# FFN chunk: expert-mask spread products on the tensor engine, and renaming of the split-schedule constants

A Trainium2 kernel in raw Bass, reviewed for correctness before it was run.

## The reference

~~~python
import numpy as np
import jax
import jax.numpy as jnp
def _softmax(x, axis=-1):
    return jax.nn.softmax(x, axis=axis)
def _gelu(x):
    return jax.nn.gelu(x, approximate=True)
def _silu(x):
    return jax.nn.silu(x)
def _sigmoid(x):
    return jax.nn.sigmoid(x)
def _layernorm(x, axis=-1, eps=1e-05):
    m = jnp.mean(x, axis=axis, keepdims=True)
    v = jnp.var(x, axis=axis, keepdims=True)
    return (x - m) / jnp.sqrt(v + eps)
def _scatter_add(tgt, idx, src, axis=0):
    return tgt.at[idx].add(src)
def _segment_sum(src, seg, n):
    return jax.ops.segment_sum(src, seg, n)
kernel_name = 'mk_macaron_d1_jaxref_r8_b83ca2'
def setup_inputs(seed: int=0):
    np.random.seed(seed)
    _w = jnp.asarray
    def _L0_attn_setup():
        import jax, jax.numpy as jnp
        import numpy as np
        MIN_TIMESCALE = 1.0
        MAX_TIMESCALE = 10000.0
        def llama_rope(x):
            B, S, N, H = x.shape
            half = H // 2
            fraction = 2.0 * jnp.arange(0, half, dtype=jnp.float32) / H
            timescale = MIN_TIMESCALE * (MAX_TIMESCALE / MIN_TIMESCALE) ** fraction
            position = jnp.arange(S, dtype=jnp.float32)[None, :, None, None]
            sinusoid = position / timescale[None, None, None, :]
            sin, cos = (jnp.sin(sinusoid), jnp.cos(sinusoid))
            xr = x.astype(jnp.float32).reshape(B, S, N, half, 2)
            x1, x2 = (xr[..., 0], xr[..., 1])
            r1 = x1 * cos - x2 * sin
            r2 = x2 * cos + x1 * sin
            out = jnp.stack((r1, r2), axis=-1).reshape(B, S, N, H)
            return out.astype(x.dtype)
        key = jax.random.key(seed)
        kx, kq, kk, kv, ko = jax.random.split(key, 5)
        B, S, D, N, H = (4, 256, 256, 16, 128)
        x = jax.random.normal(kx, (B, S, D), dtype=jnp.float32)
        wq = jax.random.normal(kq, (D, N, H), dtype=jnp.float32) / np.sqrt(D)
        wk = jax.random.normal(kk, (D, N, H), dtype=jnp.float32) / np.sqrt(D)
        wv = jax.random.normal(kv, (D, N, H), dtype=jnp.float32) / np.sqrt(D)
        wo = jax.random.normal(ko, (N, H, D), dtype=jnp.float32) / np.sqrt(N * H)
        return {'x': x, 'wq': wq, 'wk': wk, 'wv': wv, 'wo': wo}
    _L0_attn_in = _L0_attn_setup()
    def _L0_ffn_setup():
        import jax, jax.numpy as jnp
        import numpy as np
        NUM_EXPERTS = 8
        TOP_K = 2
        LORA_ALPHA = 2.0
        LORA_RANK = 16
        D_MODEL = 256
        D_HIDDEN = 704
        key = jax.random.key(seed)
        ks = jax.random.split(key, 11)
        B, S, D, H, E, R = (2, 128, D_MODEL, D_HIDDEN, NUM_EXPERTS, LORA_RANK)
        sd = 1.0 / np.sqrt(D)
        sh = 1.0 / np.sqrt(H)
        x = jax.random.normal(ks[0], (B, S, D), jnp.float32)
        gate_w = jax.random.normal(ks[1], (E, D), jnp.float32) * sd
        w_up = jax.random.normal(ks[2], (H, D), jnp.float32) * sd
        w_gate = jax.random.normal(ks[3], (H, D), jnp.float32) * sd
        w_down = jax.random.normal(ks[4], (D, H), jnp.float32) * sh
        up_A = jax.random.normal(ks[5], (E, R, D), jnp.float32) * sd
        up_B = jax.random.normal(ks[6], (E, H, R), jnp.float32) * 0.02
        gate_A = jax.random.normal(ks[7], (E, R, D), jnp.float32) * sd
        gate_B = jax.random.normal(ks[8], (E, H, R), jnp.float32) * 0.02
        down_A = jax.random.normal(ks[9], (E, R, H), jnp.float32) * sh
        down_B = jax.random.normal(ks[10], (E, D, R), jnp.float32) * 0.02
        return {'x': x, 'gate_w': gate_w, 'w_up': w_up, 'w_gate': w_gate, 'w_down': w_down, 'up_A': up_A, 'up_B': up_B, 'gate_A': gate_A, 'gate_B': gate_B, 'down_A': down_A, 'down_B': down_B}
    _L0_ffn_in = _L0_ffn_setup()
    _d = {'L0_attn_x': _L0_attn_in['x'], 'L0_attn_wq': _L0_attn_in['wq'], 'L0_attn_wk': _L0_attn_in['wk'], 'L0_attn_wv': _L0_attn_in['wv'], 'L0_attn_wo': _L0_attn_in['wo'], 'L0_ffn_gate_w': _L0_ffn_in['gate_w'], 'L0_ffn_w_up': _L0_ffn_in['w_up'], 'L0_ffn_w_gate': _L0_ffn_in['w_gate'], 'L0_ffn_w_down': _L0_ffn_in['w_down'], 'L0_ffn_up_A': _L0_ffn_in['up_A'], 'L0_ffn_up_B': _L0_ffn_in['up_B'], 'L0_ffn_gate_A': _L0_ffn_in['gate_A'], 'L0_ffn_gate_B': _L0_ffn_in['gate_B'], 'L0_ffn_down_A': _L0_ffn_in['down_A'], 'L0_ffn_down_B': _L0_ffn_in['down_B']}
    _x0 = _d['L0_attn_x']
    _d['L0_attn_x'] = jax.random.normal(jax.random.fold_in(jax.random.key(seed), 1), (2, 1024, 256), dtype=_x0.dtype)
    del _x0
    return _d
def reference(L0_attn_x, L0_attn_wq, L0_attn_wk, L0_attn_wv, L0_attn_wo, L0_ffn_gate_w, L0_ffn_w_up, L0_ffn_w_gate, L0_ffn_w_down, L0_ffn_up_A, L0_ffn_up_B, L0_ffn_gate_A, L0_ffn_gate_B, L0_ffn_down_A, L0_ffn_down_B):
    def _L0_attn_ref(x, wq, wk, wv, wo):
        import jax, jax.numpy as jnp
        import numpy as np
        MIN_TIMESCALE = 1.0
        MAX_TIMESCALE = 10000.0
        def llama_rope(x):
            B, S, N, H = x.shape
            half = H // 2
            fraction = 2.0 * jnp.arange(0, half, dtype=jnp.float32) / H
            timescale = MIN_TIMESCALE * (MAX_TIMESCALE / MIN_TIMESCALE) ** fraction
            position = jnp.arange(S, dtype=jnp.float32)[None, :, None, None]
            sinusoid = position / timescale[None, None, None, :]
            sin, cos = (jnp.sin(sinusoid), jnp.cos(sinusoid))
            xr = x.astype(jnp.float32).reshape(B, S, N, half, 2)
            x1, x2 = (xr[..., 0], xr[..., 1])
            r1 = x1 * cos - x2 * sin
            r2 = x2 * cos + x1 * sin
            out = jnp.stack((r1, r2), axis=-1).reshape(B, S, N, H)
            return out.astype(x.dtype)
        q = jnp.einsum('bsd,dnh->bsnh', x, wq)
        k = jnp.einsum('bsd,dnh->bsnh', x, wk)
        v = jnp.einsum('bsd,dnh->bsnh', x, wv)
        q = llama_rope(q)
        k = llama_rope(k)
        head_dim = q.shape[-1]
        q = q / jnp.sqrt(jnp.asarray(head_dim, q.dtype))
        S = q.shape[1]
        logits = jnp.einsum('bqnh,bknh->bnqk', q, k)
        causal = jnp.tril(jnp.ones((S, S), dtype=bool))
        logits = jnp.where(causal[None, None, :, :], logits, jnp.asarray(-1e+30, logits.dtype))
        probs = jax.nn.softmax(logits.astype(jnp.float32), axis=-1).astype(v.dtype)
        attn = jnp.einsum('bnqk,bknh->bqnh', probs, v)
        return jnp.einsum('bqnh,nhd->bqd', attn, wo)
    def _L0_ffn_ref(x, gate_w, w_up, w_gate, w_down, up_A, up_B, gate_A, gate_B, down_A, down_B):
        import jax, jax.numpy as jnp
        import numpy as np
        NUM_EXPERTS = 8
        TOP_K = 2
        LORA_ALPHA = 2.0
        LORA_RANK = 16
        D_MODEL = 256
        D_HIDDEN = 704
        B, S, D = x.shape
        H = w_up.shape[0]
        gate_logits = jnp.einsum('bsd,ed->bse', x, gate_w)
        topw, sel = jax.lax.top_k(gate_logits, TOP_K)
        topw = jax.nn.softmax(topw.astype(jnp.float32), axis=1).astype(x.dtype)
        xt = x.reshape(-1, D)
        wf = topw.reshape(-1, TOP_K)
        sf = sel.reshape(-1, TOP_K)
        base_up = xt @ w_up.T
        base_gate = xt @ w_gate.T
        mixed_h = jnp.zeros((xt.shape[0], H), x.dtype)
        lora_down = jnp.zeros_like(xt)
        for e in range(NUM_EXPERTS):
            c = jnp.sum(jnp.where(sf == e, wf, 0.0), axis=1)
            lo_up = LORA_ALPHA * (xt @ up_A[e].T @ up_B[e].T)
            lo_gate = LORA_ALPHA * (xt @ gate_A[e].T @ gate_B[e].T)
            h_e = jax.nn.silu(base_up + lo_up) * (base_gate + lo_gate)
            ch = c[:, None] * h_e
            mixed_h = mixed_h + ch
            lora_down = lora_down + LORA_ALPHA * (ch @ down_A[e].T @ down_B[e].T)
        out = mixed_h @ w_down.T + lora_down
        return out.reshape(B, S, D)
    x = L0_attn_x
    x = x + 0.5 * _L0_ffn_ref(_layernorm(x, axis=-1), L0_ffn_gate_w, L0_ffn_w_up, L0_ffn_w_gate, L0_ffn_w_down, L0_ffn_up_A, L0_ffn_up_B, L0_ffn_gate_A, L0_ffn_gate_B, L0_ffn_down_A, L0_ffn_down_B)
    x = x + _L0_attn_ref(_layernorm(x, axis=-1), L0_attn_wq, L0_attn_wk, L0_attn_wv, L0_attn_wo)
    x = x + 0.5 * _L0_ffn_ref(_layernorm(x, axis=-1), L0_ffn_gate_w, L0_ffn_w_up, L0_ffn_w_gate, L0_ffn_w_down, L0_ffn_up_A, L0_ffn_up_B, L0_ffn_gate_A, L0_ffn_gate_B, L0_ffn_down_A, L0_ffn_down_B)
    return x
_drawn_inputs = setup_inputs
def setup_inputs(seed=0):
    import zlib
    import numpy as np
    out = dict(_drawn_inputs(seed))
    spreads = {}
    factors = {'L0_ffn_gate_w': 8.0,
     'L0_ffn_w_up': 8.0,
     'L0_ffn_w_gate': 8.0,
     'L0_ffn_w_down': 7.872,
     'L0_ffn_up_A': 8.0,
     'L0_ffn_up_B': 8.0,
     'L0_ffn_gate_A': 8.0,
     'L0_ffn_gate_B': 8.0,
     'L0_ffn_down_A': 8.0,
     'L0_ffn_down_B': 8.0}
    for name, (base, spread) in spreads.items():
        noise = np.random.default_rng([zlib.crc32(name.encode()), seed]).standard_normal(out[name].shape)
        drawn = base * np.exp(spread * noise) if base else spread * noise
        out[name] = jnp.asarray(drawn.astype(out[name].dtype))
    for name, factor in factors.items():
        out[name] = (out[name] * factor).astype(out[name].dtype)
    return out
~~~

## The kernel before

This version passed the check below.

Parts that the change does not touch are left out, as marked.

~~~python
from contextlib import ExitStack
import numpy as np
import concourse.bass as bass
from concourse import mybir
ALU = mybir.AluOpType
ACT = mybir.ActivationFunctionType
AX = mybir.AxisListType
F32 = mybir.dt.float32
F32R = mybir.dt.float32r
BF16 = mybir.dt.bfloat16
U32 = mybir.dt.uint32
I32 = mybir.dt.int32
ds = bass.ds
P = 128
BATCH, SEQ, D = 2, 1024, 256
TOKENS = BATCH * SEQ
TILES = TOKENS // P
SEQ_TILES = SEQ // P
KT = D // P
CHUNK = 512
CHUNKS = TOKENS // CHUNK
CT = CHUNK // P
HEADS, HD = 16, 128
PAIRS = HEADS // 2
EXPERTS, RANK, HIDDEN = 8, 16, 704
ER = EXPERTS * RANK
FULL = HIDDEN // P
TAIL = HIDDEN - FULL * P
HT = FULL + 1
ALPHA = 2.0
EPS = 1e-5
SCALE = 1.0 / float(np.sqrt(np.float32(HD)))
MASKED = -1e30
HUGE = 3.0e38
BASE_TILES = 2 * FULL + 1
LORA_TILES = 2 * FULL + 2
OFF_A = 0
OFF_ROUTE = OFF_A + KT * 2 * ER
OFF_BASE = OFF_ROUTE + KT * EXPERTS
OFF_LORA = OFF_BASE + KT * BASE_TILES * P
OFF_DOWN_A = OFF_LORA + LORA_TILES * P
OFF_DOWN = OFF_DOWN_A + HT * ER
OFF_DOWN_B = OFF_DOWN + HT * D
FFN_COLS = OFF_DOWN_B + D
EARLY_SPLITS = 6
PIECES = 5
PIECE = FFN_COLS // PIECES
SPLITS = 2 * PIECES
SPLIT = FFN_COLS // SPLITS
assert SPLIT * SPLITS == FFN_COLS
MASK_ROWS = 4 * EXPERTS
ROUTE_CHAIN, ROUTE_MAX, ROUTE_SHIFTED, ROUTE_SUMMED = 12, 6, 7, 8
EX_M1, EX_CM1, EX_M2, EX_CM2, EX_C1, EX_C2 = range(6)
EX_COLS = 6 * P
BU, BG, L0, L1, D1, D2, OUT0, OUT1 = range(8)
SPREAD_BANKS = [BU, D1, D2, BU, D1, D2]
LN_BANKS = [(BU, BG), (L0, L1), (D1, D2), (OUT0, OUT1)]
LOGIT_BANKS = [BU, BG, D2, BU]
TURNED_BANKS = [D1, D1, D1, OUT0]
T_BANK, PV_BANK = 4, 6
MISC_BANKS = [1, 3, 7, 3, 7, 7, 7, 7]
UNITS = 4
STEPS = UNITS * SEQ_TILES
T_LAG, PV_LAG, OUT_LAG = 2, 5, 8
ROPE_LAG = 2
SPLITS_AT = {"o": 7, "v": 17, "k": 21, "q": 23}
DRAIN_STEPS = OUT_LAG + 1
EARLY_NORMS = 3
STATS_AT, STATS_STEP = [-11, -6, 6], [1, 1, 0]
NORM_AT, TURN_AT = [-1, 2, 7], [2, 3, 8]
SPLIT_AT, DRAIN_SPLITS = 3, 5
GROUPS_AT = [0, 1, 2, 3, 4, 6, 8, 10]
UNIT_GROUPS = 12
KINDS = ["v", "k", "q", "o"]
RAW_OF = {"k": 0, "q": 1, "v": 2, "o": 2}
def tile_groups(i):
    first = 1 - i % 2
    out = []
    while first <= i + 1 - i % 2:
        n = min(4, i + 2 - i % 2 - first)
        out.append((first, n))
        first += n
    return out
def build(nc, x_in, ffn_w, expand_w, attn_w, rope_w, out):
    with ExitStack() as ctx:
        def sem(name):
            return ctx.enter_context(nc.semaphore(name))
        def sbuf(stack, name, shape, dt=F32):
            return stack.enter_context(nc.sbuf_tensor(name, shape, dt))
        x_sb = sbuf(ctx, "x_sb", [P, TILES, D])
        xnT_h = sbuf(ctx, "xnT_h", [P, KT, TOKENS], F32R)
        xnT_l = sbuf(ctx, "xnT_l", [P, KT, TOKENS], F32R)
        ident = sbuf(ctx, "ident", [P, P])
        causal = sbuf(ctx, "causal", [P, SEQ], BF16)
        stats = sbuf(ctx, "stats", [P, 2, CT, 6])
        mean_var = sbuf(ctx, "mean_var", [P, 2, CT, 2])
        var_eps = sbuf(ctx, "var_eps", [P, 2, CT])
        rstd = sbuf(ctx, "rstd", [P, 2, CT])
        minus_half = sbuf(ctx, "minus_half", [P, CT])
        table_scratch = sbuf(ctx, "table_scratch", [P, 1])
        ps = ctx.enter_context(nc.psum_tensor("ps", [P, 8, 512], F32))
        with ExitStack() as st:
            w_in = sbuf(st, "w_in", [P, FFN_COLS])
        with ExitStack() as st:
# ... lines 105 to 108 left out
            w_h = sbuf(st, "w_h", [P, FFN_COLS], F32R)
            expand = sbuf(st, "expand", [P, 6, P], F32R)
            cm = sbuf(st, "cm", [P, TILES, MASK_ROWS])
            cm_pad = sbuf(st, "cm_pad", [P, CT, P])
            maskT_h = sbuf(st, "maskT_h", [P, CHUNK], F32R)
            maskT_l = sbuf(st, "maskT_l", [P, CHUNK], F32R)
            um_h = sbuf(st, "um_h", [P, 4, CHUNK], F32R)
            um_l = sbuf(st, "um_l", [P, 4, CHUNK], F32R)
# ... lines 117 to 183 left out
        mask_turned = sem("mask_turned")
        mask_high = sem("mask_high")
        mask_ready = sem("mask_ready")
        low_rank = sem("low_rank")
        spread_done = sem("spread_done")
        spread_kept = sem("spread_kept")
        um_raw = sem("um_raw")
# ... lines 191 to 264 left out
        def w_a(w, kt, gate):
            at = OFF_A + kt * 2 * ER + gate * ER
            return w[:, at:at + ER]
        def w_route(w, kt):
            at = OFF_ROUTE + kt * EXPERTS
            return w[:, at:at + P]
        def w_base(w, kt, tile):
            at = OFF_BASE + (kt * BASE_TILES + tile) * P
            return w[:, at:at + P]
        def w_lora(w, tile):
            at = OFF_LORA + tile * P
            return w[:, at:at + P]
        def w_down_a(w, m):
            at = OFF_DOWN_A + m * ER
            return w[:, at:at + ER]
        def w_down(w, m):
            at = OFF_DOWN + m * D
            return w[:, at:at + D]
        def w_down_b(w):
            return w[:, OFF_DOWN_B:OFF_DOWN_B + D]
# ... lines 285 to 340 left out
        def _(sp):
            def load_ffn():
                for n in range(PIECES):
                    at = slice(n * PIECE, (n + 1) * PIECE)
                    sp.dma_start(w_in[:, at], ffn_w[:, at]).then_inc(w_loaded[n], 16)
                sp.dma_start(expand_raw[:], expand_w).then_inc(expand_loaded, 16)
            def load(p, kind):
                sp.dma_start(w_raw[RAW_OF[kind]][:], attn_w[p, KINDS.index(kind)]).then_inc(wa_loaded[kind], 16)
            def load_pair(p):
                for kind, last, count in (("k", "k", p), ("q", "q", p), ("v", "o", p), ("o", "v", p + 1)):
                    sp.wait_ge(wa_ready[last], count)
                    sp.nop(nofuse=True)
                    load(p, kind)
            x_view = x_in.rearrange("(c t p) d -> c p t d", t=CT, p=P)
# ... lines 355 to 377 left out
        def _(pool):
# ... lines 379 to 387 left out
            def layer_norm(n, k=0):
                pool.wait_ge(ln_var, n + 1)
                pool.tensor_tensor(rstd[:, k], var_eps[:, k], minus_half[:], ALU.pow).then_inc(ln_rstd, 1)
            def split_ffn(f, n):
                pool.wait_ge(w_high, SPLITS * f + n + 1)
                at = slice(n * SPLIT, (n + 1) * SPLIT)
                low(pool, w_l[:, at], w_in[:, at], w_h[:, at]).then_inc(w_ready, 1)
            def router(f):
                pool.wait_ge(route_chain, ROUTE_CHAIN * f + ROUTE_MAX)
# ... lines 397 to 401 left out
            def ffn_chunk(g, c, f, first):
# ... lines 403 to 405 left out
                for m in range(HT):
                    rows = P if m < FULL else TAIL
                    for j in range(2 if m < FULL else 1):
                        if j == 1:
                            pool.wait_ge(hid_done, 12 * g + 2 * m + 2)
# ... lines 411 to 418 left out
                        if f == 0 and not first and (m, j) == (3, 0):
                            layer_norm(c + 3)
                    if m < FULL:
                        pool.wait_ge(mixed_high, 6 * g + m + 1)
                        low(pool, mixed_l[:, m % 2], mixed[:], mixed_h[:, m % 2]).then_inc(mixed_ready, 1)
            def ffn(f):
                if f == 0:
                    for c in range(CHUNKS):
                        layer_norm(c, c % 2)
                        if c == CHUNKS - 2:
                            split_ffn(f, 0)
                else:
                    layer_norm(2 * CHUNKS + EARLY_NORMS, EARLY_NORMS % 2)
                    pool.wait_ge(y_added, 8 * PAIRS)
                pool.iota(expert_i[:], pattern=[[1, EXPERTS]], base=0, channel_multiplier=0).then_inc(route_whole, 1)
                for n in range(1 if f == 0 else DRAIN_SPLITS, EARLY_SPLITS):
                    split_ffn(f, n)
                router(f)
                for n in range(EARLY_SPLITS, SPLITS):
                    split_ffn(f, n)
                ffn_chunk(4 * f, 0, f, True)
                if f == 0:
                    ffn_chunk(1, 1, f, False)
                with pool.Fori(2 - f, CHUNKS) as c:
                    ffn_chunk(c + 4 * f, c, f, False)
            def rope_sin(index, ch):
                pool.wait_ge(proj_swapped, index + 1)
                need(pool, proj_rot, index)
                pool.tensor_tensor(rot_sin[:], swapped[:], rope[:, 1, 512 * ch:512 * ch + 512], ALU.mult)\
                    .then_inc(proj_sin, 1)
            def attention(p, first, last):
                for t in range(STEPS + (DRAIN_STEPS if last else 0)):
                    q, s = tile_at(p, t - 1)
                    if s < STEPS and not (first and t == 0):
                        n = P * (s % SEQ_TILES + 1)
                        pool.wait_ge(inv_done, STEPS * q + s + 1)
                        pool.nop(nofuse=True)
                        pool.tensor_scalar(probs[s % 4][:, 0:n], probs[s % 4][:, 0:n], inv_sum[:, s % 4:s % 4 + 1], 1.0,
                                           ALU.mult, ALU.mult).then_inc(probs_ready, 1)
                    side = side_work(p, t, first, last)
                    if side and side[0] == "proj":
                        rope_sin(side[2], side[3] // 2)
                    turn = rotation_to_end(p, t, first, last)
                    if turn:
                        rope_low_part(pool, turn[2], turn[1], turn[3])
                    if last:
                        for c in range(EARLY_NORMS):
                            if t == STEPS + STATS_AT[c] + CT * STATS_STEP[c] + 1:
                                layer_norm(2 * CHUNKS + c, c % 2)
                        if 0 <= t - STEPS - SPLIT_AT - 1 < DRAIN_SPLITS:
                            split_ffn(1, t - STEPS - SPLIT_AT - 1)
            ffn(0)
            pool.wait_ge(rope_loaded, 16)
            for k in range(4):
                rope_sin(k, k // 2)
                if k == 1:
                    layer_norm(2 * CHUNKS - 1)
            for i in range(2):
                pool.memset(pT_h[i][:, 0, 0:P].bitcast(F32), 0.0)
                last_zero = pool.memset(pT_l[i][:, 0, 0:P].bitcast(F32), 0.0)
            last_zero.then_inc(zeroed, 1)
            attention(0, True, False)
            with pool.Fori(1, PAIRS - 1) as p:
                attention(p, False, False)
            attention(PAIRS - 1, False, True)
            ffn(1)
        @block.scalar
        def _(act):
            def split_ffn(f, n):
                act.wait_ge(w_loaded[n // 2], 16 * (f + 1))
                at = slice(n * SPLIT, (n + 1) * SPLIT)
                act.activation(w_h[:, at], w_in[:, at], ACT.Copy).then_inc(w_high, 1)
            def keep_logits(f, c):
                act.wait_ge(logitsT_done, 4 * f + c + 1)
                act.activation(logitsT(c), ps[0:EXPERTS, LOGIT_BANKS[c], :], ACT.Copy).then_inc(logitsT_kept, 1)
            def layer_norm_high(n, c, banks=(OUT0, OUT1)):
                for kt in range(KT):
                    act.wait_ge(xn_turned, KT * n + (kt + 1))
                    act.activation(xnT_h[:, kt, chunk_cols(c)], ps[:, banks[kt], :], ACT.Copy)\
                        .then_inc(xn_high, 1)
            def ffn_chunk(g, c, f, first, turns=False):
                if turns:
                    layer_norm_high(c + 2, c - 2, (D1, D2))
                act.wait_ge(mask_turned, g + 1)
                act.activation(maskT_h[:], ps[:, BU, :], ACT.Copy).then_inc(mask_high, 1)
                for e in range(EX_C2 + 1):
                    act.wait_ge(spread_done, 6 * g + e + 1)
                    act.activation(spread[:, e], ps[:, SPREAD_BANKS[e], :], ACT.Copy).then_inc(spread_kept, 1)
                    for s in ((), (), (), (0,), (1, 2), (3,))[e]:
                        act.wait_ge(um_raw, 4 * g + s + 1)
                        act.activation(um_h[:, s], (up_act, hid)[s % 2][:, s // 2], ACT.Copy).then_inc(um_high, 1)
                for m in range(HT):
                    rows = P if m < FULL else TAIL
                    act.wait_ge(base_done, 11 * g + (2 * m + 1 if m > 0 else 2))
                    if m >= 2:
# ... lines 514 to 526 left out
                act.wait_ge(mixed_used, g + 1)
                act.activation(mixed_h[0:TAIL, FULL % 2], mixed[0:TAIL], ACT.Copy).then_inc(mixed_high, 1)
                act.wait_ge(dm_raw, g + 1)
                act.activation(dm_h[:], base_gate[:, 0], ACT.Copy).then_inc(dm_high, 1)
            def ffn(f):
                if f == 0:
                    for c in range(CHUNKS):
                        layer_norm_high(c, c, LN_BANKS[c])
                        for n in range(2 * c, 2 * c + 2):
                            split_ffn(f, n)
                        if c > 0:
                            keep_logits(f, c - 1)
                else:
                    layer_norm_high(2 * CHUNKS + EARLY_NORMS - 1, EARLY_NORMS - 1, LN_BANKS[EARLY_NORMS - 1])
                    act.wait_ge(y_added, 8 * PAIRS)
                    for c in range(EARLY_NORMS):
                        keep_logits(f, c)
                    for n in range(DRAIN_SPLITS, EARLY_SPLITS):
                        split_ffn(f, n)
                    layer_norm_high(2 * CHUNKS + EARLY_NORMS, EARLY_NORMS, LN_BANKS[EARLY_NORMS])
                keep_logits(f, CHUNKS - 1)
                for n in range(2 * CHUNKS if f == 0 else EARLY_SPLITS, SPLITS):
                    split_ffn(f, n)
                act.wait_ge(expand_loaded, 16 * (f + 1))
                act.activation(expand[:].rearrange("p a b -> p (a b)"), expand_raw[:], ACT.Copy).then_inc(expand_ready, 1)
                act.wait_ge(route_chain, ROUTE_CHAIN * f + ROUTE_SHIFTED)
                act.activation(route[:], route[:], ACT.Exp).then_inc(route_exp, 1)
                act.activation(table_scratch[:], minus_half[:, 0:1], ACT.Silu)
                ffn_chunk(4 * f, 0, f, True)
                if f == 0:
                    ffn_chunk(1, 1, f, False)
# ... lines 558 to 585 left out
            def attention(p, first, last):
                for t in range(STEPS + (DRAIN_STEPS if last else 0)):
# ... lines 588 to 597 left out
                                           ACT.Copy).then_inc(pT_high, 1)
                    turn = rotation_to_end(p, t, first, last)
                    if turn:
                        rope_high(turn[2], turn[1], turn[3])
                    chunk = chunk_of_step(p, t, PV_LAG + 1, first)
                    if chunk:
                        u, c, index, _, _ = chunk
                        dst = oA_h[:, 256 * c:256 * c + 256] if u % 2 == 0 else oB_h[:, c % 2]
                        act.wait_ge(pv_done, index + 1)
                        act.activation(dst, ps[:, PV_BANK, 0:256], ACT.Copy).then_inc(o_high, 1)
                    side = side_work(p, t, first, last)
                    if side and side[0] == "v":
                        value_high(side[2], side[1], side[3], misc_bank(t))
                    if t < STEPS:
                        view, a, n = score_view(t % 2, t % SEQ_TILES)
                        act.wait_ge(max_done, STEPS * p + t + 1)
                        if not (first and t < 4):
                            act.wait_ge(turned, groups_through(*tile_at(p, t - 4)))
                        act.activation(probs[t % 4][:, 0:a * n].rearrange("p (a n) -> p a n", a=a), view, ACT.Exp,
                                       bias=neg_max[:, t % 4:t % 4 + 1], scale=-1.0,
                                       accum_out=row_sum[:, t % 4:t % 4 + 1]).then_inc(exp_done, 1)
                    if first and t < 2:
                        rope_high(2 + t, 0, 2 + t)
                    if first and t == 0:
                        layer_norm_high(2 * CHUNKS - 1, CHUNKS - 1)
                    if side and side[0] == "proj":
                        swap_halves(side[2], misc_bank(t))
                    for kind, at in SPLITS_AT.items():
                        if t == at and (kind == "o" or not last):
                            split_pair(kind, p + (kind != "o"))
                    if last:
                        for c in range(EARLY_NORMS):
                            if t == STEPS + TURN_AT[c] + 1:
                                layer_norm_high(2 * CHUNKS + c, c, LN_BANKS[c])
                        if 0 <= t - STEPS - SPLIT_AT < DRAIN_SPLITS:
                            if t == STEPS + SPLIT_AT:
                                act.wait_ge(scores_done, STEPS * PAIRS)
                            split_ffn(1, t - STEPS - SPLIT_AT)
            ffn(0)
            act.activation(table_scratch[:], minus_half[:, 0:1], ACT.Exp)
            act.wait_ge(out_done, 2 * CHUNKS)
            for kind in "kq":
                split_pair(kind, 0)
            swap_halves(0, 0)
            swap_halves(1, 1)
            split_pair("v", 0)
            rope_high(0, 0, 0)
            rope_high(1, 0, 1)
            swap_halves(2, 2)
            swap_halves(3, 3)
            attention(0, True, False)
            with act.Fori(1, PAIRS - 1) as p:
                attention(p, False, False)
            attention(PAIRS - 1, False, True)
            ffn(1)
        @block.vector
        def _(dve):
            def layer_norm_stats(n, c, k=0):
                for tt in range(CT):
                    tile_stats(c, tt, k, tt == CT - 1)
                aggregate(n, k)
            def tile_stats(c, tt, k, is_last):
                ins = dve.bn_stats(stats[:, k, tt, :], x_sb[:, ds(CT * c + tt, 1), :].rearrange("p a d -> p (a d)"))
                if is_last:
                    ins.then_inc(ln_stats, 1)
            def aggregate(n, k):
                dve.wait_ge(ln_stats, n + 1)
                dve.nop(nofuse=True)
                for tt in range(CT):
                    ins = dve.bn_aggr(mean_var[:, k, tt, :], stats[:, k, tt, :])
# ... lines 668 to 743 left out
            def norm_before(g, c, m, j):
                if m == 2:
                    if j == 0:
                        dve.wait_ge(x_updated, 2 * g)
                        dve.nop(nofuse=True)
                    for tt in (2 * j, 2 * j + 1):
                        tile_stats(c - 1, tt, 0, tt == CT - 1)
# ... lines 751 to 754 left out
            def ffn_chunk(g, c, f, first, turns=False):
                need(dve, mask_turned, g)
                dve.tensor_copy(cm_pad[:, :, 0:MASK_ROWS], cm[:, ds(CT * c, CT), :]).then_inc(cm_padded, 1)
                if turns:
                    layer_norm_low(c + 2, c - 2, (D1, D2))
                dve.wait_ge(mask_high, g + 1)
                low(dve, maskT_l[:], ps[:, BU, :], maskT_h[:]).then_inc(mask_ready, 1)
                dve.wait_ge(low_rank, 2 * g + 2)
                for s in range(4):
# ... lines 764 to 769 left out
                def weigh_base_gate(g, m, j):
                    rows = P if m < FULL else TAIL
                    if m < FULL:
                        src, c_j = ps[:, BG, :], spread[:, EX_C1 + j]
                    else:
# ... lines 775 to 778 left out
                for m in range(HT):
                    rows = P if m < FULL else TAIL
                    dve.wait_ge(base_done, 11 * g + min(2 * m + 2, 11))
                    weigh_base_gate(g, m, 0)
# ... lines 783 to 785 left out
                    for j in range(2):
                        if m < FULL:
                            up_src, gate_src, n = ps[:, L0, :], ps[:, L1, :], 22 * g + 4 * m + 2 * j + 1
                        else:
                            up_src, gate_src, n = ps[0:TAIL, L0 + j, :], ps[TAIL:2 * TAIL, L0 + j, :], 22 * g + 21 + j
                        dve.wait_ge(lora_done, n)
                        dve.tensor_tensor(up_act[0:rows, j], up_src, base_up[0:rows, m % 2], ALU.add).then_inc(up_summed, 1)
                        if m < FULL:
                            dve.wait_ge(lora_done, n + 1)
                        dve.wait_ge(base_gate_kept, 12 * g + 2 * m + j + 1)
# ... lines 796 to 808 left out
                        if f == 0 and not first:
                            norm_before(g, c, m, j)
                    if m == FULL:
                        dve.wait_ge(mixed_ready, 5 * g + 5)
                        dve.wait_ge(hid_done, 12 * g + 12)
# ... lines 814 to 819 left out
                for j in range(2):
                    ins = dve.tensor_tensor(base_gate[:, j], ps[:, D1 + j, :], spread[:, (EX_M1, EX_M2)[j]], ALU.mult)
                ins.then_inc(dm_parts, 1)
                dve.wait_ge(dm_parts, g + 1)
# ... lines 824 to 826 left out
            def ffn(f):
# ... lines 828 to 839 left out
                else:
                    dve.wait_ge(y_added, 8 * PAIRS)
                    dve.nop(nofuse=True)
                    last = 2 * CHUNKS + EARLY_NORMS
                    layer_norm_stats(last, EARLY_NORMS, EARLY_NORMS % 2)
# ... lines 845 to 848 left out
                router(f)
                ffn_chunk(4 * f, 0, f, True)
                if f == 0:
                    ffn_chunk(1, 1, f, False)
# ... lines 853 to 880 left out
            def norm_early(n, c, d):
                k = c % 2
                if d == STATS_AT[c]:
                    dve.wait_ge(y_added, 8 * PAIRS - (6, 4, 2)[c])
                    dve.nop(nofuse=True)
                for tt in range(CT):
                    if d == STATS_AT[c] + tt * STATS_STEP[c]:
# ... lines 888 to 899 left out
            def attention(p, first, last):
                for t in range(STEPS + (DRAIN_STEPS if last else 0)):
# ... lines 902 to 913 left out
                    if t < STEPS:
                        view, a, n = score_view(t % 2, t % SEQ_TILES)
                        dve.wait_ge(scores_done, STEPS * p + t + 1)
                        dve.nop(nofuse=True)
                        dve.tensor_tensor_reduce(out=view, in0=view,
                                                 in1=causal[:, SEQ - a * n:].rearrange("p (a n) -> p a n", a=a),
# ... lines 920 to 924 left out
                    if first and t == 0:
                        layer_norm_low(2 * CHUNKS - 1, CHUNKS - 1)
                    tile = tile_of_step(p, t, T_LAG + 1, first)
                    if tile:
                        q, s = tile
                        i = s % SEQ_TILES
                        half = P * (i % 2)
                        for n, (slot, count) in enumerate(tile_groups(i)):
                            dve.wait_ge(pT_high, groups_before(q, s) + n + 1)
                            bank = T_BANK + (GROUPS_AT[i] + n) % 2
                            low(dve, pT_l[i // 2 % 2][:, slot:slot + count, half:half + P],
                                ps[:, bank, 0:P * count].rearrange("p (a b) -> p a b", a=count),
                                pT_h[i // 2 % 2][:, slot:slot + count, half:half + P]).then_inc(pT_ready, 1)
                    side = side_work(p, t, first, last)
                    if side and side[0] == "proj":
                        rope_cos(side[2], side[3], misc_bank(t))
                    elif side:
                        value_low(side[2], side[1], side[3], misc_bank(t))
                    chunk = chunk_of_step(p, t, PV_LAG + 1, first)
                    if chunk:
                        u, c, index, _, _ = chunk
                        h, l = ((oA_h[:, 256 * c:256 * c + 256], oA_l[:, 256 * c:256 * c + 256]) if u % 2 == 0
                                else (oB_h[:, c % 2], oB_l[:, c % 2]))
                        dve.wait_ge(o_high, index + 1)
                        low(dve, l, ps[:, PV_BANK, 0:256], h).then_inc(o_ready, 1)
                    if t % 2 == 0:
                        invert_sum(p, t, first)
                    for kind, at in SPLITS_AT.items():
                        if t == at + 1 and (kind == "o" or not last):
                            split_pair(kind, p + (kind != "o"))
                    if last:
                        for c in range(EARLY_NORMS):
                            norm_early(2 * CHUNKS + c, c, t - STEPS)
            ffn(0)
            for kind in "kq":
                split_pair(kind, 0)
            dve.wait_ge(rope_loaded, 16)
            rope_cos(0, 0, 0)
            rope_cos(1, 1, 1)
            dve.wait_ge(x_updated, 2 * CHUNKS)
            layer_norm_stats(2 * CHUNKS - 1, CHUNKS - 1)
            rope_sum(0, 0)
            rope_low_part(dve, 0, 0, 0)
            rope_sum(1, 1)
            rope_cos(2, 2, 2)
            rope_low_part(dve, 1, 0, 1)
            rope_cos(3, 3, 3)
            split_pair("v", 0)
            layer_norm(2 * CHUNKS - 1, CHUNKS - 1, dst=xn_last)
            attention(0, True, False)
            with dve.Fori(1, PAIRS - 1) as p:
                attention(p, False, False)
            attention(PAIRS - 1, False, True)
            ffn(1)
        @block.tensor
        def _(pe):
# ... lines 981 to 1004 left out
            def turn_logits(f, chunks):
                for c in chunks:
                    pe.wait_ge(logitsT_kept, 4 * f + c + 1)
                    for tt in range(CT):
                        at = EXPERTS * (CT * c + tt)
                        ins = pe.transpose(ps[:, TURNED_BANKS[c], at:at + EXPERTS], logitsT(c)[:, P * tt:P * tt + P],
                                           ident[0:EXPERTS, 0:EXPERTS])
                ins.then_inc(logits_ready, 1)
            def down_b(g):
                pe.wait_ge(dm_ready, g + 1)
                for tt in range(CT):
                    cols = slice(P * tt, P * tt + P)
                    ins = product(ps[:, OUT0 + tt // 2, D * (tt % 2):D * (tt % 2) + D], (dm_h[:, cols], dm_l[:, cols]),
                                  (w_down_b(w_h), w_down_b(w_l)), False, True, skip=True)
                    if tt % 2 == 1:
                        ins.then_inc(out_done, 1)
# ... lines 1021 to 1026 left out
                                      xnT(kt, chunk_cols(c)), kt == 0, kt == KT - 1)
                    ins.then_inc(low_rank, 1)
            def turn_before(n, g):
                pe.wait_ge(dm_parts, g)
                layer_norm(n, xn, (D1, D2))
            def ffn_chunk(g, c, f, first, turns=False):
                cols = chunk_cols(c)
                def base(bank, tile):
                    for kt in range(KT):
                        ins = product(ps[:, bank, :], (w_base(w_h, kt, tile), w_base(w_l, kt, tile)), xnT(kt, cols),
                                      kt == 0, kt == KT - 1)
                    ins.then_inc(base_done, 1)
                if first:
                    base(BG, FULL)
                else:
                    low_rank_products(g, c, (0,))
                    if turns:
                        turn_before(c + 2, g)
                    low_rank_products(g, c, (1,))
                pe.wait_ge(cm_padded, g + 1)
                need(pe, base_up_kept, 6 * g)
                need(pe, base_gate_kept, 12 * g)
                for tt in range(CT):
                    ins = pe.transpose(ps[:, BU, P * tt:P * tt + P], cm_pad[:, tt, :], ident[:])
                ins.then_inc(mask_turned, 1)
                if not first:
                    base(BG, FULL)
                pe.wait_ge(mask_ready, g + 1)
                for e in range(EX_C2 + 1):
                    bank = SPREAD_BANKS[e]
                    if turns and e == 1:
                        pe.wait_ge(xnT_ready, KT * (c + 3))
                    if e >= 3:
                        pe.wait_ge(spread_kept, 6 * g + e - 2)
                    pe.matmul(ps[:, bank, :], expand[:, e], maskT_h[:], start=True, stop=False)
                    pe.matmul(ps[:, bank, :], expand[:, e], maskT_l[:], start=False, stop=True).then_inc(spread_done, 1)
                def lora(bank, tile, s, start=True, stop=True):
                    return product(ps[:, bank, :], (w_lora(w_h, tile), w_lora(w_l, tile)), (um_h[:, s], um_l[:, s]), start, stop)
                def down_a(m, j):
                    if m == FULL and j == 1:
                        pe.wait_ge(tail_ready, 2 * g + 1)
                    else:
                        pe.wait_ge(hid_ready, 11 * g + 2 * m + j + 1)
                    if m == 0 and j == 0:
                        pe.wait_ge(spread_kept, 6 * g + 6)
                    return product(ps[:, D1 + j, :], (w_down_a(w_h, m), w_down_a(w_l, m)),
                                   (hid_h[:, m % 2, j], hid_l[:, m % 2, j]), m == 0, m == HT - 1)
                def down(m):
                    if m < FULL:
                        pe.wait_ge(mixed_ready, 5 * g + m + 1)
                    else:
                        pe.wait_ge(tail_ready, 2 * g + 2)
                    if m == 0:
                        if first:
                            pe.wait_ge(xnT_ready, (2 * f + 1) * KT * CHUNKS)
                        else:
                            pe.wait_ge(x_updated, 2 * g)
                    for tt in range(CT):
                        tok = slice(P * tt, P * tt + P)
                        ins = product(ps[:, OUT0 + tt // 2, D * (tt % 2):D * (tt % 2) + D],
                                      (mixed_h[:, m % 2, tok], mixed_l[:, m % 2, tok]),
                                      (w_down(w_h, m), w_down(w_l, m)), m == 0 and tt % 2 == 0, False, skip=True)
                    return ins
                for m in range(HT):
                    if m == 0:
                        pe.wait_ge(spread_kept, 6 * g + 4)
                    else:
                        pe.wait_ge(base_up_kept, 6 * g + m)
                    if m < FULL:
                        base(BU, m)
                        if m > 0:
                            pe.wait_ge(base_gate_kept, 12 * g + 2 * m)
                            base(BG, FULL + m)
                        elif not first:
                            down_b(g - 1)
                        if m >= 2:
                            down(m - 2)
                        for j in range(2):
# ... lines 1105 to 1115 left out
                            if m > 0 or j > 0:
                                pe.wait_ge(gate_summed, 12 * g + 2 * m + j)
                            lora(L1, FULL + m, 2 * j + 1).then_inc(lora_done, 1)
                            if m > 0:
                                down_a(m - 1, j)
                    else:
                        base(BU, 2 * FULL)
                        for j in range(2):
                            pe.wait_ge((up_summed, gate_summed)[j], 12 * g + 2 * m)
                            lora(L0 + j, 2 * FULL, 2 * j, True, False)
                            lora(L0 + j, 2 * FULL + 1, 2 * j + 1, False, True).then_inc(lora_done, 1)
                            down_a(m - 1, j)
                down(HT - 3).then_inc(mixed_used, 1)
# ... lines 1129 to 1132 left out
            def ffn(f):
# ... lines 1134 to 1149 left out
                low_rank_products(4 * f, 0, (1,))
                pe.wait_ge(w_ready, SPLITS * f + EARLY_SPLITS)
                pe.wait_ge(expand_ready, f + 1)
                ffn_chunk(4 * f, 0, f, True)
                if f == 0:
                    ffn_chunk(1, 1, f, False)
# ... lines 1156 to 1167 left out
            def project(index, u, k, bank):
                kind = "kq"[k % 2]
                h, l = wa_h[kind], wa_l[kind]
                head, b, at = u % 2, u // 2, 512 * (k // 2)
                cols = slice(SEQ * b + at, SEQ * b + at + 512)
                bank_free(bank)
                bank_user[bank] = "proj", index
# ... lines 1175 to 1202 left out
            def scores(p, t, first):
# ... lines 1204 to 1213 left out
                for part_at in range(a):
# ... lines 1215 to 1218 left out
                    ins = product(dst, (qT_h[:, u % 2, rows], qT_l[:, u % 2, rows]),
                                  (kT_h[:, u % 2, keys], kT_l[:, u % 2, keys]), True, True)
                ins.then_inc(scores_done, 1)
            def turn(q, s):
# ... lines 1223 to 1248 left out
            def project_out(b, c, index, q, bank):
# ... lines 1250 to 1253 left out
                for half in range(2):
                    at = slice(256 * c + P * half, 256 * c + P * half + P)
                    for head in range(2):
                        o = ((oA_h[:, at], oA_l[:, at]) if head == 0 else
                             tuple(v[:, c % 2, P * half:P * half + P] for v in (oB_h, oB_l)))
                        ins = product(ps[:, bank, 256 * half:256 * half + 256], o,
# ... lines 1260 to 1341 left out
def kernel(**inputs):
# ... lines 1343 to 1355 left out
    args = [nc.dram_tensor(n, a.shape, mybir.dt.from_np(a.dtype), kind="ExternalInput").ap() for n, a in arrays.items()]
    out = nc.dram_tensor("out", (TOKENS, D), F32, kind="ExternalOutput").ap()
# ... lines 1358 to 1361 left out
~~~

## The change

The two selection masks, `EX_M1` and `EX_M2`, hold only zeros and ones, so their rounded high half is already exact. The change drops the low-half matmul for those two spreads and lets the tensor engine start the first one as soon as `maskT_h` exists. The wait for the low half moves to `EX_CM1`, the first spread that uses it. The schedule constants get distinct names, and an assert records which weight columns the early splits must cover.

~~~diff
--- before.py
+++ after.py
@@ -47,8 +47,9 @@
 PIECE = FFN_COLS // PIECES
 SPLITS = 2 * PIECES
 SPLIT = FFN_COLS // SPLITS
 assert SPLIT * SPLITS == FFN_COLS
+assert OFF_LORA + (FULL + 1) * P <= EARLY_SPLITS * SPLIT
 MASK_ROWS = 4 * EXPERTS
 ROUTE_CHAIN, ROUTE_MAX, ROUTE_SHIFTED, ROUTE_SUMMED = 12, 6, 7, 8
 EX_M1, EX_CM1, EX_M2, EX_CM2, EX_C1, EX_C2 = range(6)
 EX_COLS = 6 * P
@@ -62,14 +63,14 @@
 UNITS = 4
 STEPS = UNITS * SEQ_TILES
 T_LAG, PV_LAG, OUT_LAG = 2, 5, 8
 ROPE_LAG = 2
-SPLITS_AT = {"o": 7, "v": 17, "k": 21, "q": 23}
+PAIR_SPLITS_AT = {"o": 7, "v": 17, "k": 21, "q": 23}
 DRAIN_STEPS = OUT_LAG + 1
 EARLY_NORMS = 3
 STATS_AT, STATS_STEP = [-11, -6, 6], [1, 1, 0]
 NORM_AT, TURN_AT = [-1, 2, 7], [2, 3, 8]
-SPLIT_AT, DRAIN_SPLITS = 3, 5
+DRAIN_SPLIT_AT, DRAIN_SPLITS = 3, 5
 GROUPS_AT = [0, 1, 2, 3, 4, 6, 8, 10]
 UNIT_GROUPS = 12
 KINDS = ["v", "k", "q", "o"]
 RAW_OF = {"k": 0, "q": 1, "v": 2, "o": 2}
@@ -464,10 +465,10 @@
                     if last:
                         for c in range(EARLY_NORMS):
                             if t == STEPS + STATS_AT[c] + CT * STATS_STEP[c] + 1:
                                 layer_norm(2 * CHUNKS + c, c % 2)
-                        if 0 <= t - STEPS - SPLIT_AT - 1 < DRAIN_SPLITS:
-                            split_ffn(1, t - STEPS - SPLIT_AT - 1)
+                        if 0 <= t - STEPS - DRAIN_SPLIT_AT - 1 < DRAIN_SPLITS:
+                            split_ffn(1, t - STEPS - DRAIN_SPLIT_AT - 1)
             ffn(0)
             pool.wait_ge(rope_loaded, 16)
             for k in range(4):
                 rope_sin(k, k // 2)
@@ -621,19 +622,19 @@
                     if first and t == 0:
                         layer_norm_high(2 * CHUNKS - 1, CHUNKS - 1)
                     if side and side[0] == "proj":
                         swap_halves(side[2], misc_bank(t))
-                    for kind, at in SPLITS_AT.items():
+                    for kind, at in PAIR_SPLITS_AT.items():
                         if t == at and (kind == "o" or not last):
                             split_pair(kind, p + (kind != "o"))
                     if last:
                         for c in range(EARLY_NORMS):
                             if t == STEPS + TURN_AT[c] + 1:
                                 layer_norm_high(2 * CHUNKS + c, c, LN_BANKS[c])
-                        if 0 <= t - STEPS - SPLIT_AT < DRAIN_SPLITS:
-                            if t == STEPS + SPLIT_AT:
+                        if 0 <= t - STEPS - DRAIN_SPLIT_AT < DRAIN_SPLITS:
+                            if t == STEPS + DRAIN_SPLIT_AT:
                                 act.wait_ge(scores_done, STEPS * PAIRS)
-                            split_ffn(1, t - STEPS - SPLIT_AT)
+                            split_ffn(1, t - STEPS - DRAIN_SPLIT_AT)
             ffn(0)
             act.activation(table_scratch[:], minus_half[:, 0:1], ACT.Exp)
             act.wait_ge(out_done, 2 * CHUNKS)
             for kind in "kq":
@@ -948,9 +949,9 @@
                         dve.wait_ge(o_high, index + 1)
                         low(dve, l, ps[:, PV_BANK, 0:256], h).then_inc(o_ready, 1)
                     if t % 2 == 0:
                         invert_sum(p, t, first)
-                    for kind, at in SPLITS_AT.items():
+                    for kind, at in PAIR_SPLITS_AT.items():
                         if t == at + 1 and (kind == "o" or not last):
                             split_pair(kind, p + (kind != "o"))
                     if last:
                         for c in range(EARLY_NORMS):
@@ -1050,17 +1051,22 @@
                     ins = pe.transpose(ps[:, BU, P * tt:P * tt + P], cm_pad[:, tt, :], ident[:])
                 ins.then_inc(mask_turned, 1)
                 if not first:
                     base(BG, FULL)
-                pe.wait_ge(mask_ready, g + 1)
+                pe.wait_ge(mask_high, g + 1)
                 for e in range(EX_C2 + 1):
                     bank = SPREAD_BANKS[e]
                     if turns and e == 1:
                         pe.wait_ge(xnT_ready, KT * (c + 3))
                     if e >= 3:
                         pe.wait_ge(spread_kept, 6 * g + e - 2)
-                    pe.matmul(ps[:, bank, :], expand[:, e], maskT_h[:], start=True, stop=False)
-                    pe.matmul(ps[:, bank, :], expand[:, e], maskT_l[:], start=False, stop=True).then_inc(spread_done, 1)
+                    if e in (EX_M1, EX_M2):
+                        pe.matmul(ps[:, bank, :], expand[:, e], maskT_h[:], start=True, stop=True).then_inc(spread_done, 1)
+                    else:
+                        if e == EX_CM1:
+                            pe.wait_ge(mask_ready, g + 1)
+                        pe.matmul(ps[:, bank, :], expand[:, e], maskT_h[:], start=True, stop=False)
+                        pe.matmul(ps[:, bank, :], expand[:, e], maskT_l[:], start=False, stop=True).then_inc(spread_done, 1)
                 def lora(bank, tile, s, start=True, stop=True):
                     return product(ps[:, bank, :], (w_lora(w_h, tile), w_lora(w_l, tile)), (um_h[:, s], um_l[:, s]), start, stop)
                 def down_a(m, j):
                     if m == FULL and j == 1:
~~~

## The check

The check is the build for the chip, then a run in the instruction-level simulator with its race detector on. The run must end, and the outputs must be finite and agree with the reference within bounds. The ways it can end:

A. it passes
B. a data race: two accesses to the same memory (SBUF, PSUM or DRAM) that nothing orders, a PSUM bank conflict among them
C. a semaphore race: a wait that different increments can meet, or an increment or clear that is not ordered with a wait and can change what the wait sees
D. deadlock or hang: instructions wait on each other for ever, whether the build finds the cycle, the simulator stops, or the run times out
E. NaN or inf turns up in an output or on the way
F. wrong values: finite, but they differ from the reference by more than the check allows
G. a read of memory that was never written or still holds another tile's data, or an access out of bounds
H. the build refuses the kernel: no space, an operand or instruction that the hardware rules do not allow, or a check of the builder such as low-precision accumulation
I. the chip stops the program with an error

## The review, before the run

**Least trusted place: the earlier start of spread 0, and bank BU.**

The old line `pe.wait_ge(mask_ready, g + 1)` guarded two things. It said that `maskT_l` was written, and it said that DVE had finished reading the transposed mask in PSUM.

The chain on BU in chunk g is as follows.
- PE transposes `cm_pad` into `ps[:, BU, ...]` and increments `mask_turned`.
- ACT waits `mask_turned >= g + 1`, copies `ps[:, BU, :]` to `maskT_h`, and increments `mask_high`.
- DVE waits `mask_high >= g + 1`, then runs `low(dve, maskT_l[:], ps[:, BU, :], maskT_h[:])`, which reads all of BU again and increments `mask_ready`.
- PE runs spread e = 0 into `SPREAD_BANKS[0]`, which is BU, with `start=True`.

After the change PE enters spread 0 on `pe.wait_ge(mask_high, g + 1)`. That is the same event that releases DVE's read of BU. The new `pe.wait_ge(mask_ready, g + 1)` comes at e == `EX_CM1` = 1, after the spread 0 matmul has been issued.

For g = 0, `mask_high` reaching 1 releases both engines. PE then overwrites 128 partitions by 512 columns of BU while DVE subtracts `maskT_h` from the same words.

Other orderings were looked for.
- With `first`, `base(BG, FULL)` ran earlier, so PE goes straight from the transposes to the wait and then to the matmul.
- Without `first`, `base(BG, FULL)` runs between. It only delays PE and waits on nothing that DVE does after its `low`.
- `need(pe, base_up_kept, 6 * g)` and `need(pe, base_gate_kept, 12 * g)` precede the transposes and concern the previous chunk.
- `spread_kept` is waited on only from e = 3.
- In DVE program order `low` comes directly after `mask_high`, and no increment from it reaches PE before `mask_ready`.

The read and the write are therefore unordered in every chunk of both FFNs. The Trainium skill's PSUM page says a tensor-engine write meeting another engine's access in the same bank and quadrant is a collision, with wrong data for the reader. If the matmul wins, `maskT_l` becomes the spread mask minus `maskT_h`, which would also corrupt the CM and C spreads. The race detector should report the overlap first.

**Checked and found safe**
- `maskT_h`: ACT writes it before `mask_high`, and PE waits for that. The next chunk's overwrite waits `mask_turned`, which PE increments after its earlier spreads, in order.
- `maskT_l`: first read by PE at e = 1, behind `mask_ready`. DVE's next write follows the next `mask_high`, which is behind PE's spreads.
- `spread_done`: each branch increments once per e, so six per chunk. ACT waits `6 * g + e + 1`, which still matches.
- Banks at e >= 3: `6 * g + e - 2` gives `6g+1` for BU, so spread 0 has been kept before reuse. D1 and D2 follow the same pattern.
- Accumulation: the single matmul has `start=True, stop=True`; the others keep their start/stop pairs.
- Deadlock: `mask_ready` depends on `mask_high`, then `mask_turned`, and never on a spread. No cycle appears.
- Numerics: a 0/1 mask is exact in its high half, so the dropped products are zero. `EX_CM*` and `EX_C*` keep the low half.
- Assert: `OFF_BASE` = 528, `OFF_LORA` = 528 + 2·11·128 = 3344, plus 6·128 = 4112. `FFN_COLS` = 7440 and `SPLIT` = 744, so 6·744 = 4464 and the assert holds.
- Renames: every visible use of `SPLITS_AT` and `SPLIT_AT` is converted on the Pool, ACT and DVE sides, with unchanged values.

**Chances:** A 3%, B 92%, C 1%, D 1%, E 0.5%, F 1.5%, G 0.5%, H 0.3%, I 0.2%.

Forecast: B

## The result

The version failed with a data race.

~~~text
PsumBankConflict: PSUM bank conflict (core 0): PE WRITE(ps) and the earlier DVE READ(ps) both use PSUM bank 0, partitions 0-31, and nothing orders them: the earlier instruction is DVE instruction #110 and engine PE is only synchronized with DVE instructions through #109. Two engines may not access one 2048-byte PSUM bank within the same 32-partition quadrant at the same time, reads included and whether or not their bytes overlap (here partitions 0-127 on DVE and 0-127 on PE): the bank is one single-ported RAM per partition and the hardware does not arbitrate. On trn2 the NEFF runs to completion and NRT reports TRAINIUM_NC_ERROR_TYPE_PSUM_COLLISION (NRT_EXEC_COMPLETED_WITH_ERR, code 1004), a colliding read can return corrupted data and a colliding Activation or DVE write is mostly dropped; measured for every pairing of a PE write, an Activation read or write and a DVE read or write in one block, clean across quadrants and across banks. Order the two with a semaphore wait, or put them on different banks. (neuron-cc's scheduler fences such pairs, in a pass concourse does not run; Tile serializes the accesses to each PSUM bank.)
Prior Instruction I-3590 : DVE TensorTensor wait:S[mask_high]>=1 out=[dt.float32r@maskT_l_set:[[512, 128], [1, 512]]] in=[dt.float32@ps_set:[[4096, 128], [1, 512]], dt.float32@maskT_h_set:[[512, 128], [1, 512]]] op=AluOpType.subtract  update:S[mask_ready]++1
Current Instruction I-6895 :  PE Matmult wait:S[mask_high]>=1 out=[dt.float32@ps_set:[[4096, 128], [1, 512]]] in=[dt.float32r@maskT_h_set:[[512, 128], [1, 512]], dt.float32r@expand_set:[[768, 128], [1, 128]]] start_tensor_calc=True stop_tensor_calc=True tile_size=(128, 128) tile_position=(0, 0)  update:S[spread_done]++1
~~~

## The repair

A later version passed the same check. Against the failing version:

~~~diff
--- before.py
+++ after.py
@@ -1046,30 +1046,28 @@
                     low_rank_products(g, c, (1,))
                 pe.wait_ge(cm_padded, g + 1)
                 need(pe, base_up_kept, 6 * g)
                 need(pe, base_gate_kept, 12 * g)
                 for tt in range(CT):
                     ins = pe.transpose(ps[:, BU, P * tt:P * tt + P], cm_pad[:, tt, :], ident[:])
                 ins.then_inc(mask_turned, 1)
                 if not first:
                     base(BG, FULL)
-                pe.wait_ge(mask_high, g + 1)
+                pe.wait_ge(mask_ready, g + 1)
                 for e in range(EX_C2 + 1):
                     bank = SPREAD_BANKS[e]
                     if turns and e == 1:
                         pe.wait_ge(xnT_ready, KT * (c + 3))
                     if e >= 3:
                         pe.wait_ge(spread_kept, 6 * g + e - 2)
                     if e in (EX_M1, EX_M2):
                         pe.matmul(ps[:, bank, :], expand[:, e], maskT_h[:], start=True, stop=True).then_inc(spread_done, 1)
                     else:
-                        if e == EX_CM1:
-                            pe.wait_ge(mask_ready, g + 1)
                         pe.matmul(ps[:, bank, :], expand[:, e], maskT_h[:], start=True, stop=False)
                         pe.matmul(ps[:, bank, :], expand[:, e], maskT_l[:], start=False, stop=True).then_inc(spread_done, 1)
                 def lora(bank, tile, s, start=True, stop=True):
                     return product(ps[:, bank, :], (w_lora(w_h, tile), w_lora(w_l, tile)), (um_h[:, s], um_l[:, s]), start, stop)
                 def down_a(m, j):
                     if m == FULL and j == 1:
                         pe.wait_ge(tail_ready, 2 * g + 1)
                     else:
                         pe.wait_ge(hid_ready, 11 * g + 2 * m + j + 1)
~~~

## Which parts matter

Each of these was run through the same check:

- only the part of the repair at lines 1055 to 1055 (from `pe.wait_ge(mask_high, g + 1)`) of the failing version: passed the check
- only the part of the repair at lines 1065 to 1066 (from `if e == EX_CM1:`) of the failing version: failed with a data race, as before

## Why

The failing line is `pe.wait_ge(mask_high, g + 1)` ahead of the spread loop. It replaced `pe.wait_ge(mask_ready, g + 1)`, which moved inside the loop under `if e == EX_CM1:`.

The old wait protected more than the operand `maskT_l`. PE transposes `cm_pad` into `ps[:, BU, ...]`, and two engines then read that bank in turn:

1. ACT runs `act.activation(maskT_h[:], ps[:, BU, :], ACT.Copy).then_inc(mask_high, 1)`.
2. DVE passes `dve.wait_ge(mask_high, g + 1)`. It then runs `low(dve, maskT_l[:], ps[:, BU, :], maskT_h[:]).then_inc(mask_ready, 1)`, reading the same bank a second time.

`SPREAD_BANKS` is `[BU, D1, D2, BU, D1, D2]`, so spread 0 writes BU. BU is 0, which is "PSUM bank 0" in the message. After the change, `mask_high` reaching `g + 1` releases DVE's read and PE's overwrite together. The wait on `mask_ready` comes at e = 1, after the e = 0 matmul has been issued.

The message fits chunk g = 0, e = 0. Both instructions show `wait:S[mask_high]>=1`. The DVE one is a subtract from `ps_set` into `maskT_l_set` that updates `mask_ready`. The PE one has both start and stop set and updates `spread_done`. Only `EX_M1` = 0 and `EX_M2` = 2 have that form, and e = 2 goes to bank D2, so this one is e = 0. PE knows of DVE only "through #109", and the subtract is #110.

The lines between do not help. `base(BG, FULL)` merely delays PE when it sits there, and for the `first` chunk it was issued earlier. The `spread_kept` wait starts at e = 3 and concerns ACT.

**The repair.** Line 1055 again waits on `mask_ready`. That increment is attached to DVE's subtract, so the bank has been read in full before PE writes it. DVE waited on `mask_high` first, so `maskT_h` is covered as well. This is a real ordering, not a silenced check. It gives up the early start of spread 0.

The run with only line 1055 passed, so that line is the cure. Deleting the inner wait at lines 1065 to 1066 is tidying: with the outer wait in place it is redundant. Made alone, that deletion failed with a data race as before, since it leaves PE on `mask_high` only.

The single-matmul form for `EX_M1` and `EX_M2`, the renames and the new assert all remain in the version that passed. None of them caused the failure.

**Not settled.** The report names one pair, in g = 0. By the code the same pair is unordered in every chunk, but no run shows a later one. Whether the simulated values would have been wrong is not shown. The early start might be kept by giving spread 0 a bank that no other engine is still reading or writing, with the `spread_kept` waits adjusted to match; this was not run.

## On a chip

It can do harm on a chip: the Trainium skill's PSUM page reports that a matmul write meeting a VectorE read in one bank and quadrant raises a collision error (status 1004) and that the reader mostly gets wrong data; the tool message names the same status and says that a colliding read can return corrupted data. Here the damaged reader would be the subtract that makes `maskT_l`. One semaphore increment releases both engines, so overlap is plausible, but no run on a chip is shown.

## The review in hindsight

The review was right, in cause and in letter. The deciding step was to say that the old wait "guarded two things", the writing of `maskT_l` and DVE's reading of BU, and then to read `SPREAD_BANKS[0]` as that same bank. It then looked for any other edge from DVE's subtract to PE and found none, which is what the message reports. It also named g = 0 as the case where `mask_high` reaching 1 frees both.

One small step rests on the paragraph under The change and could not be checked in the printed code. The review lists as safe that "a 0/1 mask is exact in its high half", yet the lines that fill `cm` are left out, so the values in the `EX_M1` and `EX_M2` rows could not be read. The later version that keeps the single matmul passed, so the drop is within the check's bounds.

## What to carry to other kernels

When a wait is moved later or replaced by an earlier event, list everything it ordered: the operand it is named for, and also the buffers that the signalling instruction was still reading. Splitting a value into high and low halves as this kernel does reads the source twice, here on two engines, and the source is not free before both reads are done. For PSUM, check by bank that every read and write by another engine is ordered before a matmul, whatever its `start` flag, writes the bank again. The PSUM page's rule is to guard by bank and quadrant.
